# A change to a kernel

A Trainium2 kernel in raw Bass. Each change is traced through the code before it is run; then its result is given, and at the end why.

## The inputs

The reference program's inputs, by name, type and shape:

~~~text
L0_attn_x: float32 [32, 512, 256]
L0_attn_Wq: float32 [256, 256]
L0_attn_bq: float32 [256]
L0_attn_Wk: float32 [256, 256]
L0_attn_bk: float32 [256]
L0_attn_Wv: float32 [256, 256]
L0_attn_bv: float32 [256]
L0_attn_Wp: float32 [256, 256]
L0_attn_bp: float32 [256]
L0_attn_Wo: float32 [256, 256]
L0_attn_bo: float32 [256]
L0_attn_u: float32 [1, 16, 1, 16]
L0_attn_v: float32 [1, 16, 1, 16]
L0_ffn_gate_w: float32 [256, 8]
L0_ffn_w1: float32 [8, 256, 1024]
L0_ffn_w2: float32 [8, 1024, 256]
~~~

## The kernel

This version passes the check below. Parts that the changes do not touch are left out, as marked.

~~~python
from contextlib import ExitStack
import numpy as np
import concourse.bass as bass
from concourse import mybir
ALU = mybir.AluOpType
ACT = mybir.ActivationFunctionType
F32 = mybir.dt.float32
F32R = mybir.dt.float32r
BF16 = mybir.dt.bfloat16
U32 = mybir.dt.uint32
AX_X = mybir.AxisListType.X
P = 128
D = 256
DC = D // P
B = 32
S = 512
TT = S // P
H = 16
HD = D // H
NQ = 4
QH = H // NQ
GH = 2
ROWS = P // GH
COPIES = ROWS // HD
MH = P // HD
NE = 8
F = 1024
FC = F // P
CAP = 2 * S // NE
HALF = B // 2
GB = 4
# ... lines 32 to 35 left out
def wait(eng, sem, value):
    if isinstance(value, int) and value <= 0:
        return
    eng.wait_ge(sem, value)
def wait_alone(eng, sem, value):
    wait(eng, sem, value)
    if not isinstance(value, int):
        eng.nop(nofuse=True)
class Shared:
    def __init__(self, nc, ctx):
        def sb(name, words, dt=F32):
            return ctx.enter_context(nc.sbuf_tensor(name, [P, words], dt))
        self.ident = sb("ident", P)
# ... lines 49 to 76 left out
def shape_constants():
# ... lines 78 to 82 left out
    ident = np.eye(P, dtype=np.float32)
    first_row = (np.arange(2)[None, :] * HALF + np.arange(P)[:, None] // NE).astype(np.float32) * np.float32(S)
    picks_high = ((1, 1, 0, 0), (1, 0, 1, 0))
    spread = np.zeros((P, 2, 2, P), np.float32)
    for head in range(MH):
        for kind in range(2):
            for copy in range(COPIES):
                row = head % GH * ROWS + copy * HD
                spread[head * HD:(head + 1) * HD, kind, 1 - picks_high[kind][copy], row:row + HD] = np.eye(HD)
    return sinusoid, ident, first_row, spread
def attention_phase(nc, x, gate_w, w, w1, w2, consts, xn_d, xt_d, xs_d, att_d, sums_d, shared):
    sin_d, ident_d, first_row_d, spread_d = consts
    NS = 4
    PACK = P // 4
# ... lines 97 to 99 left out
    LAG = 2
    NX = 8
    NW = 4
    BH = 2 * H
    QUADS = 2 * NQ
    GROUPS = BH // GH
    NG8 = H // GH
    TILES = BH // MH
    QUERIES, KEYS = 0, 1
    ITERS = B // 2
    with ExitStack() as ctx:
        m = Memory(nc, ctx, "att")
        ident, picks, chosen = shared.ident, shared.picks, shared.chosen
        w1s, w2s = shared.weights()
        xg = shared.tokens()
        spread_at = (QH // GH * HD, QH // GH * HD + MH // GH * P + HD)
        spread_back = (QH // GH * HD, HD)
        spread = m.sb("spread", [P, spread_at[1] + MH // GH * P], F32R)
# ... lines 118 to 122 left out
        shifted = m.sb("shifted", [P, NX, TT, S])
        wst = shifted[:, 1].rearrange("p t s -> p (t s)").rearrange("p (k c n) -> p k c n", k=4, c=DC)
        sinus = shifted[:, 0].rearrange("p t s -> p (t s)")[:, 0:DC * S].rearrange("p (c s) -> p c s", c=DC)
        flat = shifted[:, :, :, :].rearrange("p k t s -> p (k t s)")
# ... lines 127 to 134 left out
        kc = m.sb("kc", [P, 2, S], F32R)
        qu = m.sb("qu", [P, 2, S], F32R)
        qv = m.sb("qv", [P, 2, S], F32R)
        kd = m.sb("kd", [P, 2, S], F32R)
        val = m.sb("val", [P, 2, TT, H, HD + 1])
        xo = shared.ring[:, :].rearrange("p (k t c) -> p k t c", k=NW, t=TT)
        mn = m.sb("mn", [P, NX, TT])
        pt = m.sb("pt", [P, TT, S])
        osb = m.sb("osb", [P, 2, QH, P])
        rows = shared.gathered[:, DC * S:(DC + 2) * S].rearrange("p (h s) -> p h s", h=2)
        best = m.sb("best", [P, 2, CAP])
        first_row = m.sb("first_row", [P, 2])
        scores_t = pt[:, 0:2]
        probs = pt[:, 2:4].rearrange("p h (t r) -> p h t r", t=TT)
        small = osb[:, :, :, :].rearrange("p k h t -> p (k h t)")
        top, den, inv = (small[:, k * P:(k + 1) * P] for k in range(3))
        gw = small[:, 3 * P:3 * P + DC * (2 * PACK - NE)].rearrange("p (c n) -> p c n", c=DC)
        stats = small[:, 4 * P:4 * P + NS * TT * 6].rearrange("p (n t k) -> p n t k", n=NS, t=TT)
        mv = small[:, 5 * P:5 * P + NS * TT * 2].rearrange("p (n t k) -> p n t k", n=NS, t=TT)
        sd = small[:, 6 * P:6 * P + NS * TT].rearrange("p (n t) -> p n t", n=NS)
        rstd = small[:, 6 * P + NS * TT:6 * P + 2 * NS * TT].rearrange("p (n t) -> p n t", n=NS)
        eps = small[:, 7 * P:7 * P + 1]
        where = chosen[:, :].bitcast(U32).rearrange("p (h r) -> p h r", h=2)
        token = picks[:, :].bitcast(F32).rearrange("p (h r) -> p h r", h=2)
        quad = m.ps("quad", [P, 2, 2, S])
        xp, sp_ = quad[:, 0], quad[:, 1]
        tp = m.ps("tp", [P, 2, S])
        gate = sp_.rearrange("p h (t r) -> p h t r", t=TT)
        g3 = gate.rearrange("p h t (b e) -> p (h t b) e", e=NE)
        p3 = probs.rearrange("p h t (b e) -> p (h t b) e", e=NE)
        qn_k = qn[:, 1]
        op = m.ps("op", [P, S])
        mp = m.ps("mp", [P, S])
        bias_k, bias_p = vectors[:, 1], vectors[:, 2]
        gate_in = m.sem("gate_in")
        padded = m.sem("padded")
        spread_zero = m.sem("spread_zero")
        eps_set = m.sem("eps_set")
        x_in = [m.sem(f"x_in{s}") for s in range(NS)]
        stat = m.sem("stat")
        aggr = m.sem("aggr")
        root = m.sem("root")
        recip = m.sem("recip")
        normed = m.sem("normed")
        turned = m.sem("turned")
        copied = m.sem("copied")
        scored = m.sem("scored")
        kept = m.sem("kept")
        xn_stored = [m.sem(f"xn_stored{s}") for s in range(NS)]
        xt_stored = [m.sem(f"xt_stored{s}") for s in range(NS)]
        by_token = m.sem("by_token")
        step = m.sem("step")
        exped = m.sem("exped")
        by_expert = m.sem("by_expert")
        row = m.sem("row")
# ... lines 190 to 228 left out
        x_written = [m.sem(f"x_written{k}") for k in range(NX)]
        x_shifted = [m.sem(f"x_shifted{k}") for k in range(NX)]
# ... lines 231 to 233 left out
        t_full = m.sem("t_full")
        t_out_dve = m.sem("t_out_dve")
        t_out_act = m.sem("t_out_act")
# ... lines 237 to 239 left out
        def even_group(kk, last):
            g = kk // GH + 1
            return g if kk % GH == 0 and not (last and g >= GROUPS) else None
        def odd_group(kk, last):
            g = (kk + 7) // GH
            return g if kk % GH == 1 and not (last and g >= GROUPS) else None
        def query_tile(kk, last):
            t = (kk + 3) // MH + 1
            return t if kk % MH == 5 and not (last and t >= TILES) else None
        def key_tile(kk, last):
            t = (kk - 3) // MH + 1
            return t if kk % MH == 3 and not (last and t >= TILES) else None
        def values_at(kk, last):
            half = {9: 0, H - 1: 1}.get(kk % H)
            return (kk // H + 1, half) if half is not None and not (last and kk // H + 1 >= 2) else None
# ... lines 255 to 259 left out
        def of_slot(kk):
            return kk % NX, kk // NX
        def of_head(kk):
            j = kk % GH
            return slice(j * ROWS, (j + 1) * ROWS)
        with nc.Block() as block:
            @block.sync
            def _(sp):
# ... lines 268 to 279 left out
                sp.dma_start(ident[:, :], ident_d).then_inc(gate_in, 16)
# ... lines 281 to 286 left out
                for kind in range(2):
                    for k in range(MH // GH):
                        rows = slice(k * GH * HD, (k + 1) * GH * HD)
                        at = spread_at[kind] + k * P
                        sp.dma_start(spread[rows, at:at + P].bitcast(F32), spread_d[rows, kind, 0]).then_inc(const_in, 16)
# ... lines 292 to 308 left out
                def write_x(i, kk):
                    slot, turn = of_slot(kk)
                    wait_alone(sp, x_shifted[slot], (i * (BH // NX) + turn) * 16)
                    for half in range(2):
                        rows = slice(2 * half, 2 * half + 2)
                        wait_alone(sp, x_out, (i * BH + kk) * 2 + half + 1)
                        sp.dma_start(xs_d[slot].rearrange("(p t c) -> p t c", t=TT, c=S + 1)[:, rows], xo[:, kk % NW, rows]).then_inc(x_written[slot], 16)
                def store_o(i, q):
                    wait_alone(sp, o_out, i * QUADS + q + 1)
                    at = bass.ds(i * 2 + q // NQ, 1)
                    dst = att_d[at].rearrange("o (q h v) t -> (o q) v h t", q=NQ, h=QH)
                    for t in range(TT):
                        sp.dma_start(dst[q % NQ, :, :, t * P:(t + 1) * P], osb[32 * t:32 * t + HD, q % 2]).then_inc(o_stored[q % 2], 16)
                    for t in range(TT):
                        row = 32 * t + HD
                        sp.dma_start(sums_d[at].rearrange("o (q h) t -> (o q) h t", q=NQ)[q % NQ:q % NQ + 1, :, t * P:(t + 1) * P],
# ... lines 325 to 330 left out
                def body(i):
                    first = isinstance(i, int) and i == 0
                    last = isinstance(i, int) and i == ITERS - 1
                    for kk in range(BH):
# ... lines 335 to 338 left out
                        if kk % QH == 0 and not (first and kk < 2 * QH):
                            store_o(i, kk // QH - 2)
                        if last and kk == BH - 2:
                            for k in range(NX):
                                sp.wait_ge(x_written[k], B * H // NX * 32)
                            load_first(sp, w1, 0, w1s).then_inc(shared.w1_in, 16)
                            load_second(sp, w2, 0, w2s).then_inc(shared.w2_in, 16)
                for i in range(ITERS):
                    body(i)
                store_o(ITERS - 1, QUADS - 2)
                store_o(ITERS - 1, QUADS - 1)
# ... lines 350 to 352 left out
            def _(pool):
                pool.memset(spread[:, :].bitcast(F32), 0.0).then_inc(spread_zero, 1)
                pool.memset(val[:, :, :, :, :], 0.0).then_inc(ones_set, 1)
                wait_alone(pool, ones_set, 1)
                pool.memset(val[:, :, :, :, HD:HD + 1], 1.0).then_inc(ones_set, 1)
# ... lines 358 to 362 left out
                def split_queries(v, k, spread_full, high, low):
                    wait_alone(pool, spread_full, v * (MH // GH))
                    pool.tensor_copy(by_tile(qc[:, k, 0]), in_order(qn[:, k])).then_inc(high, 1)
                    wait_alone(pool, high, v + 1)
                    pool.tensor_tensor(by_tile(qc[:, k, 1]), in_order(qn[:, k]), by_tile(qc[:, k, 0].bitcast(F32)),
                                       ALU.subtract).then_inc(low, 1)
# ... lines 369 to 376 left out
                def keys(i, t):
                    v = i * TILES + t
                    wait_alone(pool, k_kept, v + 1)
                    wait_alone(pool, kd_full, v * (MH // GH))
# ... lines 381 to 383 left out
                def split_xt(b, s):
                    wait_alone(pool, xt_in, (b + 1) * 16)
                    wait_alone(pool, q_full, (b - 1) * (H // MH))
                    wait_alone(pool, k_full, (b - 1) * (H // MH))
# ... lines 388 to 391 left out
                def read_x(i, kk):
                    slot, turn = of_slot(kk)
                    wait_alone(pool, x_written[slot], (i * (BH // NX) + turn + 1) * 32)
                    wait_alone(pool, t_full, (i * BH + kk - NX + 1) * TT)
                    pool.dma_start(shifted[:, slot], xs_d[slot][S:S + S * S].rearrange("(p t c) -> p t c", t=TT, c=S)).then_inc(x_shifted[slot], 16)
# ... lines 397 to 400 left out
                keys(0, 0)
# ... lines 402 to 412 left out
                def body(i):
                    last = isinstance(i, int) and i == ITERS - 1
                    for kk in range(BH):
                        t = kk // MH + 1
                        if not (last and kk + LEAD - 2 >= BH):
                            read_x(i, kk + LEAD - 2)
                        if kk % MH == 4 and not (last and t >= TILES):
                            keys(i, t)
                        if kk % MH == 5 and not (last and t >= TILES):
                            with_u(i, t)
                        if kk % MH == 6 and t % 2 and not last:
                            split_xt(i * 2 + 2 + t // 2, t // 2)
                        if kk % MH == MH - 1 and not (last and t + 1 >= TILES):
                            with_v(i, t + 1)
                for i in range(ITERS):
# ... lines 428 to 437 left out
            def _(act):
# ... lines 439 to 442 left out
                def copy_turned(b):
                    act.wait_ge(turned, b + 1)
                    wait(act, xt_stored[b % NS], b // NS * 16)
                    wait(act, scored, b - NS + 1)
                    act.activation(xts[:, b % NS].rearrange("p c (q t) -> p c q t", t=TT),
                                   quad[:, b % 2].rearrange("p c (t q) -> p c q t", t=TT), ACT.Copy).then_inc(copied, 1)
# ... lines 449 to 451 left out
                def keep_queries(i, t):
                    v = i * TILES + t
                    act.wait_ge(q_full, v + 1)
                    wait(act, qu_low, v)
                    wait(act, qv_low, v)
                    wait(act, k_low, v)
# ... lines 458 to 464 left out
                for b in range(B):
# ... lines 466 to 471 left out
                        keep_positions(b - 3)
                    if b == 5:
                        act.activation(wqkv[:, 0], wst[:, 0:3], ACT.Copy).then_inc(w_high, 1)
                    if 6 <= b < 6 + NG8 // 2:
                        g = 2 * (b - 6) + 1
                        act.wait_ge(p_spread, g + 1)
                        act.activation(pos[:, g], op[:, :], ACT.Copy).then_inc(p_out_act, 1)
                    if b == 22:
                        act.wait_ge(biased, 2)
                        keep_queries(0, 0)
                    if b == 25:
                        keep_keys(0, 0)
                copy_turned(B - 1)
                def x_evacuate(i, kk, half):
                    if half == 0 and not (isinstance(i, int) and i * BH + kk < NW):
                        slot, turn = of_slot(kk - NW)
                        act.wait_ge(x_written[slot], (i * (BH // NX) + turn + 1) * 32)
                    act.wait_ge(x_full, (i * BH + kk) * 2 + half + 1)
                    act.activation(xo[:, kk % NW, 2 * half:2 * half + 2, 1:S + 1], xp[:, :, :], ACT.Copy).then_inc(x_out, 1)
                def exponential(i, kk, t):
                    act.wait_ge(added, (i * BH + kk) * TT + t + 1)
                    act.activation(shifted[:, kk % NX, t], shifted[:, kk % NX, t], ACT.Exp, bias=mn[:, kk % NX, t:t + 1],
                                   scale=-1.0).then_inc(exp_done, 1)
                def t_evacuate(i, kk):
                    n = i * BH + kk
                    act.wait_ge(t_full, (n + 1) * TT)
                    wait(act, o_full, n)
                    act.activation(pt[:, TT - 1], tp[:, 1], ACT.Copy).then_inc(t_out_act, 1)
                def o_evacuate(i, q):
                    u = i * QUADS + q
                    act.wait_ge(o_full, (u + 1) * QH)
                    wait(act, o_stored[q % 2], (u - q % 2) * (TT * 16))
                    act.activation(osb[:, q % 2].rearrange("p h t -> p (h t)"), op[:, :], ACT.Copy).then_inc(o_out, 1)
                act.wait_ge(edge_set, 1)
                for k in range(LEAD - 1):
                    x_evacuate(0, k, 0)
                    x_evacuate(0, k, 1)
                    if k == 0:
                        act.wait_ge(scored, B)
                        act.activation(scores_t, tp[:, :, :], ACT.Copy).then_inc(kept, 1)
                act.wait_ge(step, 2)
                act.activation(p3, p3, ACT.Exp).then_inc(exped, 1)
                x_evacuate(0, LEAD - 1, 0)
                x_evacuate(0, LEAD - 1, 1)
                keep_queries(0, 1)
                exponential(0, 0, 0)
                def body(i):
                    first = isinstance(i, int) and i == 0
                    last = isinstance(i, int) and i == ITERS - 1
                    for kk in range(BH):
                        positions = not (last and kk + LEAD >= BH)
                        queries = query_tile(kk - 1, last) if kk else None
                        keys = key_tile(kk - 1, last) if kk else None
                        if not (first and kk == 0):
                            exponential(i, kk - 1, 1)
# ... lines 527 to 529 left out
                        if keys is not None:
                            keep_keys(i, keys)
                        if positions:
                            x_evacuate(i, kk + LEAD, 0)
                        if not (first and kk == 0):
# ... lines 535 to 538 left out
                        if not (first and kk < LAG):
                            t_evacuate(i, kk - LAG)
                        if kk % QH == 2 and not (first and kk < QH):
                            o_evacuate(i, kk // QH - 1)
                for i in range(ITERS):
                    body(i)
                for t in range(1, TT):
                    exponential(ITERS, -1, t)
                for k in range(LAG):
                    t_evacuate(ITERS, k - LAG)
                o_evacuate(ITERS - 1, QUADS - 1)
            @block.vector
            def _(dve):
# ... lines 552 to 560 left out
                def normalise(b):
# ... lines 562 to 565 left out
                    wait(dve, xn_stored[k], b // NS * 16)
                    wait(dve, turned, b - NS + 1)
                    for t in range(TT):
                        ins = dve.tensor_scalar(xn[:, k, t], xin[:, k, t], mv[:, k, t, 0:1], rstd[:, k, t:t + 1], ALU.subtract, ALU.mult)
                    ins.then_inc(normed, 1)
# ... lines 571 to 574 left out
                def qv_evacuate(i, g):
                    v = i * GROUPS + g
                    dve.wait_ge(qv_full, v + 1)
                    wait(dve, x_full, (v - 1) * GH * 2)
                    dve.tensor_copy(qv[:, g % 2], mp[:, :]).then_inc(qv_out, 1)
                def qu_evacuate(i, g):
                    v = i * GROUPS + g
                    dve.wait_ge(qu_full, v + 1)
                    wait(dve, s_full, (v - 1) * GH * TT)
                    dve.tensor_copy(qu[:, g % 2], mp[:, :]).then_inc(qu_out, 1)
                def kd_evacuate(i, g):
                    v = i * GROUPS + g
                    dve.wait_ge(kd_full, v + 1)
                    wait(dve, s_full, (v - 1) * GH * TT)
                    dve.tensor_copy(kd[:, g % 2], mp[:, :]).then_inc(kd_out, 1)
                def stage_v(i, bb, half):
                    b = i * 2 + bb
                    dve.wait_ge(v_full, b * 2 + half + 1)
                    wait(dve, o_full, (b - 1) * H)
                    dve.tensor_tensor(val[:, bb % 2, 2 * half:2 * half + 2, :, 0:HD],
                                      mp[:, :].rearrange("p (t h v) -> p t h v", t=2, h=H),
                                      bv[:, :].rearrange("p (h v) -> p h v", h=H).unsqueeze(1).to_broadcast([P, 2, H, HD]),
                                      ALU.add).then_inc(v_ready, 1)
                def add(i, kk, t):
                    n = i * BH + kk
                    if t == 0:
                        slot, turn = of_slot(kk)
                        wait_alone(dve, x_shifted[slot], (i * (BH // NX) + turn + 1) * 16)
                    wait_alone(dve, s_full, n * TT + t + 1)
                    dve.tensor_tensor_reduce(out=shifted[:, kk % NX, t], in0=sp_[:, t % 2], in1=shifted[:, kk % NX, t], scale=-0.25,
                                             scalar=-NEG, op0=ALU.add, op1=ALU.min,
                                             accum_out=mn[:, kk % NX, t:t + 1]).then_inc(added, 1)
                def t_evacuate(i, kk, t):
                    n = i * BH + kk
                    dve.wait_ge(t_full, n * TT + t + 1)
                    if t == 0:
                        wait(dve, o_full, n)
                    dve.tensor_copy(pt[:, t], tp[:, t % 2]).then_inc(t_out_dve, 1)
                def pick(n):
                    k, j = divmod(n, 6)
                    h, eight = j % 2, slice(8 * k, 8 * k + 8)
                    wait(dve, taken[h], 3 * k + j // 2)
                    if j < 2:
                        dve.max(best[:, h, eight], rows[:, h]).then_inc(taken[h], 1)
                    elif j < 4:
                        dve.max_index(where[:, h, eight], best[:, h, eight], rows[:, h]).then_inc(taken[h], 1)
                    else:
                        dve.match_replace(rows[:, h], best[:, h, eight], rows[:, h], -1.0).then_inc(taken[h], 1)
                def list_tokens():
                    for h in range(2):
                        dve.wait_ge(taken[h], 3 * (CAP // 8))
                        dve.tensor_copy(token[:, h], where[:, h]).then_inc(listed, 1)
                    for h in range(2):
                        dve.wait_ge(listed, h + 1)
                        dve.tensor_scalar(token[:, h], token[:, h], first_row[:, h:h + 1], None, ALU.add).then_inc(listed, 1)
                def keep_lists():
                    dve.wait_ge(back, 1)
                    dve.tensor_copy(picks[:, :], mp[:, 0:2 * P]).then_inc(picked, 1)
                    dve.tensor_copy(chosen[:, :], mp[:, 2 * P:4 * P]).then_inc(picked, 1)
                statistics(0)
                for b in range(B):
                    if b + 1 < B:
                        statistics(b + 1)
                    normalise(b)
                    if b == 2:
                        dve.wait_ge(const_in, 16 * CONST_LOADS)
# ... lines 641 to 677 left out
                dve.tensor_copy(rows[:, :, :], tp[:, :, :]).then_inc(row, 1)
                dve.wait_ge(row, 1)
                def body(i):
                    first = isinstance(i, int) and i == 0
                    last = isinstance(i, int) and i == ITERS - 1
                    for kk in range(BH):
                        even, odd = even_group(kk, last), odd_group(kk, last)
                        values = values_at(kk, last)
                        turning = not (first and kk < LAG)
                        add(i, kk, 1)
                        add(i, kk, 2)
                        if turning:
                            t_evacuate(i, kk - LAG, 0)
                            t_evacuate(i, kk - LAG, 1)
# ... lines 692 to 698 left out
                        if turning:
                            t_evacuate(i, kk - LAG, 2)
# ... lines 701 to 711 left out
                for i in range(ITERS):
                    body(i)
                for k in range(LAG):
                    for t in range(TT - 1):
                        t_evacuate(ITERS, k - LAG, t)
            @block.tensor
            def _(pe):
                def turn_batch(b):
                    pe.wait_ge(normed, b + 1)
                    wait(pe, copied, b - 1)
                    for c in range(DC):
                        for t in range(TT):
                            ins = pe.transpose(quad[:, b % 2, c, t * P:(t + 1) * P], xn[:, b % NS, t, c * P:(c + 1) * P], ident[:, :])
                    ins.then_inc(turned, 1)
                def score(b):
                    pe.wait_ge(copied, b + 1)
                    group, v = b // 4, b % 4
                    of_group = slice(group % 4 * PACK, (group % 4 + 1) * PACK)
                    for c in range(DC):
                        ins = pe.matmul(tp[of_group, group // 4, :], gw[:, c, PACK - NE - v * NE:2 * PACK - NE - v * NE],
                                        xts[:, b % NS, c, :], start=(v == 0 and c == 0), stop=(v == 3 and c == DC - 1))
                    ins.then_inc(scored, 1)
                def project_positions(c):
                    for k in range(DC):
                        ins = pe.matmul((mp, op)[c][:, :], wst[:, 3, k, c * P:(c + 1) * P], sinus[:, k, :], start=(k == 0), stop=(k == DC - 1))
# ... lines 737 to 745 stand in the diff
                    else:
                        wait(pe, p_out_dve, g // 2)
                    c = g * GH // MH
                    spread_out((mp, op)[g % 2][:, :], KEYS, g, qc[:, c, 0], qc[:, c, 1]).then_inc(p_spread, 1)
                def project(k, t, sem):
                    s = t // DC % 2
                    for n, (wi, xi) in enumerate(SPLITS):
                        for c in range(DC):
                            ins = pe.matmul(mp[:, :], wqkv[:, wi, k, c, t % DC * P:(t % DC + 1) * P], xt[:, s, xi, c, :],
                                            start=(n == 0 and c == 0), stop=(n == 2 and c == DC - 1))
                    ins.then_inc(sem, 1)
                def project_q(i, t):
                    pe.wait_ge(xt_low, i * 2 + t // DC + 1)
                    project(0, t, q_full)
                def project_k(i, t):
                    project(1, t, k_full)
                def project_v(i, bb, half):
                    s = bb % 2
                    for t in range(2):
                        tok = (2 * half + t) * P
                        for n, (wi, xi) in enumerate(SPLITS):
                            for c in range(DC):
                                ins = pe.matmul(mp[:, t * D:(t + 1) * D], xt[:, s, xi, c, tok:tok + P], wqkv[:, wi, 2, c, :],
                                                start=(n == 0 and c == 0), stop=(n == 2 and c == DC - 1))
                    ins.then_inc(v_full, 1)
                def spread_qv(i, g):
                    v = i * TILES + g // (MH // GH)
# ... lines 773 to 775 left out
                def spread_qu(i, g):
                    v = i * TILES + g // (MH // GH)
# ... lines 778 to 780 left out
                def spread_kd(i, g):
                    t = g // (MH // GH)
# ... lines 783 to 785 left out
                def odd_done(i, kk, last):
                    v_done = i * 4 + 2 + 2 * ((kk + 1) // H) + (1 if (kk + 1) % H > 9 else 0)
                    if kk % MH == 5 and query_tile(kk, last) is not None:
                        pe.wait_ge(q_kept, (i * TILES + query_tile(kk, last) + 1) * 2)
                    elif kk % MH == 3 and key_tile(kk, last) is not None:
# ... lines 791 to 795 left out
                    elif odd_group(kk, last) is not None:
                        pe.wait_ge(qv_out, i * GROUPS + odd_group(kk, last) + 1)
                def position(i, kk, t):
                    n = i * BH + kk
                    if t == 0:
                        pe.wait_ge(qv_out, i * GROUPS + kk // GH + 1)
                    if t % 2 == 0:
                        wait(pe, x_out, n * 2 + t // 2)
                    rows = of_head(kk)
                    ins = pe.matmul(xp[:, t % 2, :], qv[rows, kk // GH % 2, t * P:(t + 1) * P], pos[rows, kk // GH % NG8, :], start=True, stop=True)
                    if t % 2:
                        ins.then_inc(x_full, 1)
                def content(i, kk, t):
                    n = i * BH + kk
                    if t == 0:
                        pe.wait_ge(qu_out, i * GROUPS + kk // GH + 1)
                        pe.wait_ge(kd_out, i * GROUPS + kk // GH + 1)
                    wait(pe, added, n * TT + t - 1)
                    rows = of_head(kk)
                    pe.matmul(sp_[:, t % 2, :], qu[rows, kk // GH % 2, t * P:(t + 1) * P], kd[rows, kk // GH % 2, :],
                              start=True, stop=True).then_inc(s_full, 1)
                def scores(i, kk, half, last):
                    for t in (2 * half, 2 * half + 1):
                        ck, ct = (kk, t + 1) if t < TT - 1 else (kk + 1, 0)
                        if not (last and ck >= BH):
# ... lines 821 to 836 stand in the diff
                    if kk % QH == 0:
                        wait(pe, o_out, i * QUADS + kk // QH)
                    for c in range(TT):
                        if c < TT - 1:
                            pe.wait_ge(t_out_dve, n * (TT - 1) + c + 1)
                        else:
                            pe.wait_ge(t_out_act, n + 1)
                        for t in range(TT):
                            ins = pe.matmul(op[32 * t:32 * t + HD + 1, kk % QH * P:(kk % QH + 1) * P], val[:, kk // H % 2, c, kk % H, :],
                                            pt[:, c, t * P:(t + 1) * P], start=(c == 0), stop=(c == TT - 1))
                    ins.then_inc(o_full, 1)
                pe.wait_ge(gate_in, 32)
                for b in range(B):
                    turn_batch(b)
                    if b:
                        score(b - 1)
                    if b == 2:
                        pe.wait_ge(const_in, 16 * CONST_LOADS)
                    if b in (2, 3):
                        project_positions(b - 2)
                    if 6 <= b < 6 + NG8 // 2:
                        pe.wait_ge(p_low, DC)
                        spread_positions(2 * (b - 6))
                        spread_positions(2 * (b - 6) + 1)
                    if b == 14:
                        pe.wait_ge(w_low, 1)
                        pe.wait_ge(xt_low, 1)
                        pe.wait_ge(p_out_dve, NG8 // 2)
                        project_v(0, 0, 0)
                    if b == 17:
                        pe.wait_ge(v_ready, 1)
                        project_v(0, 0, 1)
                    if b == 20:
                        pe.wait_ge(v_ready, 2)
# ... lines 871 to 893 left out
                for h in range(2):
                    for t in range(TT):
                        ins = pe.transpose(gate[:, h, t], scores_t[:, h, t * P:(t + 1) * P], ident[:, :])
                ins.then_inc(by_token, 1)
                pe.wait_ge(qv_out, 4)
                spread_kd(0, 0)
                for t in range(TT):
                    position(0, 4, t)
                pe.wait_ge(kd_out, 1)
                spread_qu(0, 0)
                pe.wait_ge(qu_out, 1)
                project_q(0, 1)
                pe.wait_ge(step, 2)
                content(0, 0, 0)
                pe.wait_ge(step, 5)
                for h in range(2):
                    for t in range(TT):
                        ins = pe.transpose(tp[:, h, t * P:(t + 1) * P], probs[:, h, t], ident[:, :])
                ins.then_inc(by_expert, 1)
                pe.wait_ge(q_kept, 4)
                pe.wait_ge(row, 1)
                def body(i):
                    first = isinstance(i, int) and i == 0
                    last = isinstance(i, int) and i == ITERS - 1
                    for kk in range(BH):
                        even, odd = even_group(kk, last), odd_group(kk, last)
                        values = values_at(kk, last)
                        turning = not (first and kk < LAG)
                        scores(i, kk, 0, last)
                        if not (first and kk < LAG + 1):
# ... lines 924 to 930 stand in the diff
                            if kk and odd_group(kk - 1, last) is None:
                                pe.wait_ge(qu_out, i * GROUPS + even)
                            spread_kd(i, even)
                        if odd is not None:
                            pe.wait_ge(qu_out, i * GROUPS + even_group(kk - 1, last) + 1)
# ... lines 936 to 943 stand in the diff
                        if odd is not None:
                            pe.wait_ge(qv_out, i * GROUPS + odd + 1)
                        if query_tile(kk, last) is not None:
                            project_q(i, query_tile(kk, last))
                        if key_tile(kk, last) is not None:
                            project_k(i, key_tile(kk, last))
                        if values:
                            project_v(i, *values)
                        if lists_at(i, kk):
                            pe.wait_ge(listed, 4)
                            for h in range(2):
                                pe.transpose(mp[:, h * P:(h + 1) * P], token[:, h], ident[:, :])
                                ins = pe.transpose(mp[:, (2 + h) * P:(3 + h) * P], best[:, h], ident[:, :])
                            ins.then_inc(back, 1)
                for i in range(ITERS):
# ... lines 959 to 966 stand in the diff
    MIX = 1
    with ExitStack() as ctx:
        m = Memory(nc, ctx, "ffn")
        ident = shared.ident
        picks = shared.picks[:, :].rearrange("p (b e) -> p b e", e=NE)
        probs = shared.chosen[:, :].rearrange("p (b e) -> p b e", e=NE)
        w1s, w2s = shared.weights()
        rest = shared.ring[:, DC * F + FC * D:]
        ys = rest[:, 0:2 * GB * D].rearrange("p (s k d) -> p s k d", s=2, k=GB)
        zero = rest[:, 2 * GB * D:2 * GB * D + TT * D]
        hf = rest[:, 2 * GB * D + TT * D:2 * GB * D + TT * D + 2 * S].rearrange("p (k s) -> p k s", k=2)
        xg = shared.tokens()
        w1_in, w2_in, x_in = shared.w1_in, shared.w2_in, shared.x_in
        w1p = m.sb("w1p", [P, 2, DC, F], F32R)
        w2p = m.sb("w2p", [P, 2, FC, D], F32R)
        xp = m.sb("xp", [P, 2, 2, DC, GB * CAP], F32R)
        hp = m.sb("hp", [P, 2, 2, FC, S], F32R)
        sums = m.sb("sums", [P, B * H * S // P])
        wo = m.sb("wo", [P, DC, D])
        bob = m.sb("bob", [P, D])
        heads = m.sb("heads", [P, 2 * 2, DC, S])
        tokens = m.sb("tokens", [P, 2 * 2, TT, D])
        yb = m.sb("yb", [P, 2, TT, D], BF16)
        att, inv = heads[:, 0:2], heads[:, 2:4]
# ... lines 991 to 1037 left out
        with nc.Block() as block:
            @block.sync
            def _(sp):
# ... lines 1041 to 1048 left out
                for g in range(NG):
                    rows = ffn_d[g * GB * S:(g + 1) * GB * S].rearrange("(p k r) d -> p k (r d)", p=P, r=TT)
                    sp.dma_start(rows, zero.unsqueeze(1).to_broadcast([P, GB * S // P // TT, TT * D])).then_inc(zeroed[g], 16)
# ... lines 1052 to 1057 left out
                def load_mid(b, s):
                    wait_alone(sp, a_full, b - 1)
                    sp.dma_start(att[:, s], att_d[bass.ds(b, 1)].rearrange("o (c p) t -> p (o c) t", p=P)).then_inc(m_in[s], 16)
                    for c in range(DC):
                        of_c = inv_d[bass.ds(b, 1), c * (H // DC):(c + 1) * (H // DC)]
                        sp.dma_start(inv[:, s, c], of_c.rearrange("o h t -> (o h) t").unsqueeze(1).to_broadcast([H // DC, HD, S])
# ... lines 1064 to 1069 left out
                def load_mids(g):
# ... lines 1071 to 1073 left out
                    wait(sp, stored[g % 2], g // 2 * GB * 16)
                    for k in range(GB):
                        sp.dma_start(result(g, k), mid_d[g * GB + k].rearrange("(p t) d -> p t d", p=P)).then_inc(t_in[g % 2], 16)
                def load_sums(g):
                    sp.wait_ge(y_stored[g % 2], ((NE - 1) * NG // 2 + g // 2 + 1) * GB * 16)
                    for k in range(GB):
                        b = g * GB + k
                        wait(sp, rounded, (g - 1) * GB + k + 1)
# ... lines 1082 to 1147 left out
            def _(act):
                def split_w1(e, f):
                    wait(act, up_full, (e * NG - 1) * FC + f + 1)
                    act.wait_ge(w1_in, (e + 1) * 16)
                    cols = slice(f * P, (f + 1) * P)
                    act.activation(w1p[:, 0, :, cols], w1s[:, :, cols], ACT.Copy).then_inc(w1_high, 1)
                def split_w2(e, half):
                    wait(act, (y_half, y_full)[half], e * NG * GB)
                    act.wait_ge(w2_in, (e + 1) * 16)
                    rows = slice(half * FC // 2, (half + 1) * FC // 2)
                    act.activation(w2p[:, 0, rows], w2s[:, rows, :], ACT.Copy).then_inc(w2_high, 1)
                def split_x(e, g):
                    t = e * NG + g
                    act.wait_ge(x_turned, t + 1)
                    wait(act, up_full, (t - 1) * FC)
                    act.activation(xp[:, g % 2, 0], tx[:, :, :], ACT.Copy).then_inc(x_high, 1)
                def round_sum(g, k):
                    b = g * GB + k
                    act.wait_ge(r_in[k], (g + 1) * 16)
                    wait(act, summed, b - 1)
                    act.activation(yb[:, k % 2], ysum[:, k], ACT.Copy).then_inc(rounded, 1)
                def body(e, mixing=False):
                    last = isinstance(e, int) and e == NE - 1
                    for g in range(NG):
                        t = e * NG + g
                        for f in range(FC):
                            act.wait_ge(up_full, t * FC + f + 1)
                            if f == 0:
                                wait(act, y_full, (t - 1) * GB)
                            act.activation(hp[:, g % 2, 0, f], up[:, f % 4], ACT.Gelu_apprx_tanh).then_inc(h_high, 1)
                            wait(act, h_low, t * FC + f - 1)
# ... lines 1179 to 1195 left out
            def _(dve):
# ... lines 1197 to 1200 left out
                def y_evacuate(e, g, k):
                    t = e * NG + g
                    dve.wait_ge(y_full, t * GB + k + 1)
                    if k == 0:
                        wait(dve, y_stored[g % 2], (e * (NG // 2) + g // 2) * (GB * 16))
                    prob = probs[:, g % NG * GB + k, bass.ds(e + g // NG, 1)]
                    dve.tensor_scalar(ys[:, g % 2, k], yp[:, k % 2, 0:D], prob, None, ALU.mult).then_inc(y_out, 1)
                def split_w1(e, f):
                    dve.wait_ge(w1_high, e * FC + f + 1)
                    cols = slice(f * P, (f + 1) * P)
                    dve.tensor_tensor(w1p[:, 1, :, cols], w1s[:, :, cols], w1p[:, 0, :, cols].bitcast(F32), ALU.subtract).then_inc(w1_low, 1)
                def split_w2(e, half):
                    dve.wait_ge(w2_high, e * 2 + half + 1)
                    rows = slice(half * FC // 2, (half + 1) * FC // 2)
                    dve.tensor_tensor(w2p[:, 1, rows], w2s[:, rows, :], w2p[:, 0, rows].bitcast(F32), ALU.subtract).then_inc(w2_low, 1)
                def mid_evacuate(b, s):
                    dve.wait_ge(biased, b + 1)
                    dve.wait_ge(a_full, b + 1)
                    wait(dve, m_stored[s], (b // 2) * 16 if isinstance(b, int) else (b - s) * 8)
# ... lines 1220 to 1225 left out
                def body(e, mixing=False):
                    first = isinstance(e, int) and e == 0
                    last = isinstance(e, int) and e == NE - 1
                    for g in range(NG):
                        t = e * NG + g
                        for f in range(FC):
# ... lines 1232 to 1236 left out
                            if f % 2 and not (first and g == 0):
# ... lines 1238 to 1246 left out
                        if g == 1 and first:
# ... lines 1248 to 1259 left out
            def _(pe):
                def down(e, g, k, half):
                    t = e * NG + g
                    if half == 0:
                        if k == 0:
                            pe.wait_ge(h_low, (t + 1) * FC)
                        wait(pe, y_out, t * GB + k - 1)
                    if k == 0:
                        pe.wait_ge(w2_low, e * 2 + half + (1 if g >= 0 else -1))
                    for f in range(4 * half, 4 * half + 4):
                        for s, (hi, wi) in enumerate(SPLITS):
                            ins = pe.matmul(yp[:, k % 2, 0:D], hp[:, g % 2, hi, f, k * CAP:(k + 1) * CAP], w2p[:, wi, f, :],
                                            start=(f == 0 and s == 0), stop=(f == FC - 1 and s == 2))
                    ins.then_inc((y_half, y_full)[half], 1)
                def times_wo(e, g, b):
                    pe.wait_ge(divided, b + 1)
                    pe.wait_ge(x_low, e * NG + g + 2)
                    for t in range(TT):
                        for c in range(DC):
                            ins = pe.matmul(ap[:, t], att[:, g % 2, c, t * P:(t + 1) * P], wo[:, c], start=(c == 0), stop=(c == DC - 1))
                    ins.then_inc(a_full, 1)
                def turn(e, g, after_mix=None):
                    t = e * NG + g
                    pe.wait_ge(x_in[g % 2], (e * (NG // 2) + g // 2 + 1) * (GB * 16))
                    wait(pe, x_low, t)
                    if after_mix is not None:
                        wait(pe, m_out, after_mix + 1)
                    for c in range(DC):
                        for k in range(GB):
                            ins = pe.transpose(tx[:, c, k * CAP:(k + 1) * CAP], xg[:, g % 2, k, c * P:(c + 1) * P], ident[:, :])
                    ins.then_inc(x_turned, 1)
                def body(e, mixing=False):
                    first = isinstance(e, int) and e == 0
# ... lines 1293 to 1295 left out
                    for g in range(NG):
                        t = e * NG + g
                        pe.wait_ge(x_low, t + 1)
                        for f in range(FC):
                            if g == 0:
                                pe.wait_ge(w1_low, e * FC + f + 1)
                            wait(pe, h_full, t * FC + f - 3)
                            for s, (wi, xi) in enumerate(SPLITS):
                                for c in range(DC):
                                    ins = pe.matmul(up[:, f % 4, :], w1p[:, wi, c, f * P:(f + 1) * P], xp[:, g % 2, xi, c, :],
                                                    start=(s == 0 and c == 0), stop=(s == 2 and c == DC - 1))
                            ins.then_inc(up_full, 1)
                            if f == 1 and not (last and g == NG - 1):
                                turn(e, g + 1, (e - MIX) * NG + g - 1 if mix_at(e, mixing) else None)
                            if f == 5 and mix_at(e, mixing):
                                times_wo(e, g, (e - MIX) * NG + g)
                            if not (first and g == 0):
                                down(e, g - 1, f // 2, f % 2)
                turn(0, 0)
# ... lines 1315 to 1318 left out
def build(nc, x, Wq, bq, Wk, bk, Wv, bv, Wp, bp, Wo, bo, u, v, gate_w, w1, w2, out):
    names = ("sinusoid", "ident", "first_row", "spread")
# ... lines 1321 to 1323 left out
    ffn_d = nc.dram_tensor("ffn_d", [B * S, D], F32).ap()
# ... lines 1325 to 1331 left out
    with ExitStack() as ctx:
        shared = Shared(nc, ctx)
        attention_phase(nc, x, gate_w, weights, w1, w2, (c["sinusoid"], c["ident"], c["first_row"], c["spread"]), xn_d, xt_d, xs_d,
# ... lines 1335 to 1357 left out
~~~

## The check

Each version is built for the chip and then run in the instruction-level simulator with its race detector on. The run must end, and the outputs must be finite and agree with the reference within bounds. A version can fail by a data race, a semaphore race, a deadlock, NaN or inf, wrong values, a read of memory that it has not written, or a refusal by the build. The simulator fills memory that was never written with NaN and refuses most reads of bytes that still belong to an earlier tile.

## Change 1, to the kernel above

~~~diff
--- before.py
+++ after.py
@@ -737,9 +737,11 @@
                     ins.then_inc(p_full, 1)
                 def spread_out(bank, kind, g, high, low):
                     at = spread_at[kind] + g % (MH // GH) * P
-                    pe.matmul(bank, spread[:, at:at + P], high, start=True, stop=False)
+                    half = g % (MH // GH) * GH * HD // ROWS
+                    rows = slice(half * ROWS, (half + 1) * ROWS)
+                    pe.matmul(bank, spread[rows, at:at + P], high[rows], start=True, stop=False)
                     at = at - spread_back[kind]
-                    return pe.matmul(bank, spread[:, at:at + P], low, start=False, stop=True)
+                    return pe.matmul(bank, spread[rows, at:at + P], low[rows], start=False, stop=True)
                 def spread_positions(g):
                     if g % 2:
                         wait(pe, p_out_act, g // 2)
@@ -821,16 +823,28 @@
                             content(i, ck, ct)
                         if not (last and kk + LEAD >= BH):
                             position(i, kk + LEAD, t)
-                def turn(i, kk, c):
+                def turn_half(kk, c, t, rows):
+                    first_token = t * P + rows.start
+                    return pe.transpose(tp[:, c % 2, first_token:first_token + ROWS], shifted[rows, kk % NX, t, c * P:(c + 1) * P],
+                                        ident[rows, rows])
+                def turn(i, kk, half):
                     n = i * BH + kk
+                    low, high = slice(0, ROWS), slice(ROWS, P)
+                    first, second = 2 * half, 2 * half + 1
                     pe.wait_ge(exp_done, (n + 1) * TT)
-                    if c == 1:
+                    if half == 0:
+                        wait(pe, t_out_dve, n * (TT - 1))
                         wait(pe, t_out_act, n)
                     else:
-                        wait(pe, t_out_dve, n * (TT - 1) + max(c - 1, 0))
+                        pe.wait_ge(t_out_dve, n * (TT - 1) + 2)
                     for t in range(TT):
-                        ins = pe.transpose(tp[:, c % 2, t * P:(t + 1) * P], shifted[:, kk % NX, t, c * P:(c + 1) * P], ident[:, :])
-                    ins.then_inc(t_full, 1)
+                        turn_half(kk, first, t, low)
+                        turn_half(kk, second, t, high)
+                    for t in range(TT):
+                        of_first = turn_half(kk, first, t, high)
+                        of_second = turn_half(kk, second, t, low)
+                    of_first.then_inc(t_full, 1)
+                    of_second.then_inc(t_full, 1)
                 def times_values(i, kk):
                     n = i * BH + kk
                     pe.wait_ge(v_ready, (i * 2 + kk // H + 1) * 2)
@@ -924,7 +938,6 @@
                             times_values(i, kk - LAG - 1)
                         if turning:
                             turn(i, kk - LAG, 0)
-                            turn(i, kk - LAG, 1)
                         if even is not None:
                             if not (first and kk == 0):
                                 odd_done(i, kk - 1, last)
@@ -936,8 +949,7 @@
                             spread_qv(i, odd)
                         scores(i, kk, 1, last)
                         if turning:
-                            turn(i, kk - LAG, 2)
-                            turn(i, kk - LAG, 3)
+                            turn(i, kk - LAG, 1)
                         if even is not None:
                             pe.wait_ge(kd_out, i * GROUPS + even + 1)
                             spread_qu(i, even)
@@ -959,8 +971,8 @@
                     body(i)
                 times_values(ITERS, -LAG - 1)
                 for k in range(LAG):
-                    for t in range(TT):
-                        turn(ITERS, k - LAG, t)
+                    for half in range(2):
+                        turn(ITERS, k - LAG, half)
                     times_values(ITERS, k - LAG)
 CONST_LOADS = 2 + 2 * (P // HD // GH) + 4 + 5 + 1
 def ffn_phase(nc, x, Wo, bo, w1, w2, xn_d, shared, ffn_d, att_d, sums_d, inv_d, mid_d, out):
~~~

### Trace

1. The diff in order.
 - `spread_out`: both matmuls into `bank` (`mp` or `op`) now contract 64 partitions, `rows`, chosen by `half`.
 - `turn_half`: a transpose of 64 partitions of `shifted` into 64 columns of `tp[:, c % 2]`, with `ident[rows, rows]`.
 - `turn(i, kk, half)`: two chunks per call, waits on `exp_done`, `t_out_dve`, `t_out_act`, and two increments of `t_full`.
 - Tensor body: `turn(...,0)` and `turn(...,1)` replace four calls; the tail loops over two halves.

2. Does the narrower contraction drop nonzero terms? HD=16, GH=2, MH=8, ROWS=64, so `MH // GH` is 4. The load for k writes partitions 32k to 32k+31 at columns `spread_at[kind] + k * P`. For k=0,1,2,3, `half` = 0, 32//64=0, 64//64=1, 96//64=1. Partitions 0-31 and 32-63 lie in half 0, 64-95 and 96-127 in half 1. The high operand is covered.

3. The low operand starts 32 columns (kind 0) or 16 columns (kind 1) earlier. Kind 0 stores copies 0 and 1, so the shift puts them at 2 and 3. The window also takes the last 32 columns of block k-1, which are copies 2 and 3 of its second head: zero under `picks_high` (1,1,0,0). Kind 1 takes the last 16, copy 3: zero under (1,0,1,0). For k=2 the neighbour's nonzero rows are 32-63, now excluded, but their values in the window were zero anyway. `pool.memset(spread...)` supplies the other zeros. The sums are unchanged.

4. Are the operands legal? `spread[rows, ...]` and `high[rows]` both start at partition 0 or 64, are F32R, and give K=64, M=128, N=512, one bank. The Trainium skill's TensorE page makes the row position follow the operands' start partition, and 0 and 64 are allowed. The start matmul and the accumulating one use the same rows, so no accumulation crosses row tiles.

5. Can a spread in one row half meet another in the same bank? `spread_positions` alternates `mp` and `op`, with `p_out_act` or `p_out_dve` waited before reuse. In the main body each spread is separated from the next user of `mp` by printed waits such as `pe.wait_ge(kd_out, ...)`, `pe.wait_ge(qu_out, ...)` and `pe.wait_ge(qv_out, ...)`. Some of `odd_done` is left out, but the diff leaves it alone. Nothing new appears there.

6. Transpose shapes and values. For `low`, input is [64,128], identity [64,64], output [128,64] at t*128. For `high`, `rows.start`=64, output at t*128+64, and `ident[64:128, 64:128]` is an identity block starting on partition 64 like the input. Everything is fp32. For c=0, low with t=0..3 fills columns 0-63, 128-191, 256-319, 384-447; high fills the rest. All 512 columns are written once. Nothing accumulates, so one transpose clearing bits does not remove another's data.

7. The wait counts. At n=0, half 0: `t_out_dve` 0 and `t_out_act` 0, skipped. The bank 0 increment makes `t_full` 1, bank 1 makes it 2. DVE waits 1 for `tp[:, 0]` and 2 for `tp[:, 1]`. Half 1 waits for `t_out_dve` 2, so both banks are copied; increments make 3 and 4. DVE waits 3 for chunk 2 in bank 0, ACT waits 4 for chunk 3 in bank 1. At n=10, half 0 needs `t_out_dve` 30 and `t_out_act` 10, exactly every evacuation of heads 0-9; half 1 needs 32. At the last head, n=511, they are 1533, 511, then 1535. `t_full` ends at 2048.

8. Does `of_first` cover all writes of its bank? It is the t=3 high transpose; the low ones were issued in the first loop. The TensorE page states that MATMULs complete in program order across row tiles, so both halves of bank 0 have landed at its increment. DVE may then read bank 0 while `of_second` still writes bank 1: different banks. Slot reuse in `read_x` waits for a multiple of TT, reached only with the final transpose.

9. Can the earlier wait deadlock? Half 1 needs two DVE copies where chunk 2 once needed one. DVE issues `add(i,kk,1)`, `add(i,kk,2)`, then copies 0 and 1. Those adds need content 1 and 2, from `scores(i, kk, 0, last)`, issued before the turn. Copy 0 needs `o_full` n, from the earlier `times_values`. Half 0's `t_out_act` n is the previous head's chunk 3, whose inputs were already issued. The old chunk 3 already required the same DVE count. No cycle closes. The tail's loop issues `turn` twice before each of its `times_values`, which still finds all four copies.

10. Do two row tiles write one bank together? The order is L→bank 0, H→bank 1, four times, then H→bank 0, L→bank 1, four times. Inside either loop each bank receives one row tile only, so concurrent pairs use distinct banks. The PSUM page warns that different row tiles must not access one bank at once, and a collision gives error 1004 or wrong data.

11. The crossing is the risk. L(t=3)→bank 0 is followed by H(t=3)→bank 1, then H(t=0)→bank 0. The last must pass through the same rows as H→bank 1, which streams after L began, with equal length of 64 columns. Thus L has left before H reaches bank 0. For bank 1, H(t=3) precedes H→bank 0 on the same rows, and L→bank 1 is issued behind that one. Starts and ends are in program order, so L→bank 1 follows one full H stream. No semaphore separates them; the separation rests on in-order flow plus the intervening transpose. A strict happens-before test between row tiles would object, so this does not close completely.

12. Forecast: values, counts and evacuations hold. The riskiest access is the switch of row tile per bank between the two loops of `turn`; the order `turn_half(kk, first, t, high)` before `turn_half(kk, second, t, low)` keeps a same-row transpose between the conflicting writes. A pass is more likely than not, with a PSUM bank conflict as the main alternative.

Verdict before the run: it passes the check (chance of passing: 64 in 100).

### Result

The version failed with a data race.

~~~text
PsumBankConflict: PSUM bank conflict (core 0): PE WRITE(att_tp) and the earlier PE WRITE(att_tp) both use PSUM bank 4, partitions 0-31, and nothing orders them: the earlier instruction is PE instruction #464 and engine PE is only synchronized with PE instructions through #453. PSUM collision: two Tensor Engine matmuls from different row tiles (stationary operands at SBUF partitions 0 and 64, tiling mode 64x128) write the same PSUM bank quadrant (partitions 0-127 and 0-127) without ordering. The PE array runs different row tiles of one tiling mode concurrently; on trn2 this is NRT error 1004 (PSUM_COLLISION) at 4 or more fp32 columns per matmul and silently wrong sums at 1-2 columns.
Prior Instruction I-28283 :  PE Matmult out=[dt.float32@att_tp_set+384:[[1024, 128], [1, 64]]] in=[dt.float32@ident_set:[[128, 64], [1, 64]], dt.float32@att_shifted_set+1536:[[16384, 64], [1, 128]]] start_tensor_calc=True stop_tensor_calc=True is_transpose=True tile_size=(64, 128) tile_position=(0, 0) 
Current Instruction I-28285 :  PE Matmult out=[dt.float32@att_tp_set+64:[[1024, 128], [1, 64]]] in=[dt.float32@ident_set+8256:[[128, 64], [1, 64]], dt.float32@att_shifted_set+1048576:[[16384, 64], [1, 128]]] start_tensor_calc=True stop_tensor_calc=True is_transpose=True tile_size=(64, 128) tile_position=(64, 0) 
~~~

## Trying a fix

Step 11 found it: I-28283 is the `low` transpose for t=3 (`att_tp_set+384`, position (0, 0)), I-28285 the `high` one for t=0 (`+64`, position (64, 0)). A completion wait between the two loops must order both banks' row-tile switch.

~~~diff
--- before.py
+++ after.py
@@ -235,4 +235,5 @@
         t_out_dve = m.sem("t_out_dve")
         t_out_act = m.sem("t_out_act")
+        t_crossed = m.sem("t_crossed")
         o_full = m.sem("o_full")
         o_out = m.sem("o_out")
@@ -840,5 +841,7 @@
                     for t in range(TT):
                         turn_half(kk, first, t, low)
-                        turn_half(kk, second, t, high)
+                        ins = turn_half(kk, second, t, high)
+                    ins.then_inc(t_crossed, 1)
+                    pe.wait_ge(t_crossed, n * 2 + half + 1)
                     for t in range(TT):
                         of_first = turn_half(kk, first, t, high)
~~~

The last transpose of the first loop increments `t_crossed`; in-order completion covers all eight, so both banks change row tile only after the wait. Counts run from 1 to 1024, one per `turn`, each already issued when awaited, so no cycle forms. Switches between calls stay behind the evacuation waits. Remaining risks are one more semaphore and a hidden conflict among the 64-row spreads, whose left-out prologue likely waits for each evacuation. Chance of passing: 86 in 100.

The patched version passed the check.

The pass confirms that one completion wait per `turn` orders the row-tile switch. The patch cures the fault and keeps the change; it gives up the overlap between the two loops, while pairs inside each loop stay unordered. No run tested the bank 1 switch alone. The forecast guessed at left-out lines for the first spreads; the pass shows no conflict there. The patched version was not run on a chip.

## Why change 1 failed

The deciding rule is on the Trainium skill's PSUM page: different row tiles may not access one bank at the same time, and software must synchronise them. The check does not count queue order as that. Before the change each transpose used all 128 partitions with `ident[:, :]`, so `tp` was never written from two row tiles.

The hazard class is real on trn2. Whether this pair overlaps on a chip was not run; one same-row transpose stands between the two.

The trace in hindsight. Step 11 found the exact pair, the first and last of "L(t=3)→bank 0 is followed by H(t=3)→bank 1, then H(t=0)→bank 0", and argued it away: "Thus L has left before H reaches bank 0." That took equal streams and an intervening same-row transpose as synchronisation, although the PSUM page cited in step 10 asks software to provide it. The failing `turn` waits only before its first loop and increments only after its second, so no semaphore could order the crossing. Step 11 even noted that a strict test "would object", which is what the check does, yet step 12 forecast a pass.

The bank 1 crossing has the same form: `turn_half(kk, second, t, high)` in the first loop, then `turn_half(kk, second, t, low)` in the second. The added wait stands between the loops and so orders both crossings. The counts in step 7 hold, and step 10 was right within each loop. The narrowed `spread_out` of steps 2 to 5 also stands in the patched version.

To carry over. When a transpose or matmul is split into row tiles, list for each PSUM bank the start partitions of all TensorE writes between two waits. Writes from two different row tiles of one tiling mode to the same bank and 32-partition quadrant need a semaphore wait or an explicit drain between them, and an intervening transpose or matmul on the queue is neither.
